# A change to a kernel

A Trainium2 kernel in raw Bass. Each change is traced through the code before it is run; then its result is given, and at the end why.

## The inputs

The reference program's inputs, by name, type and shape:

~~~text
L0_attn_hidden_states: float32 [4, 512, 512]
L0_attn_w_q_down: float32 [512, 192]
L0_attn_w_q_up_nope: float32 [192, 4096]
L0_attn_w_q_up_rope: float32 [192, 2048]
L0_attn_w_kv_down: float32 [512, 64]
L0_attn_w_k_rope: float32 [512, 64]
L0_attn_w_uk: float32 [4096, 64]
L0_attn_w_uv: float32 [4096, 64]
L0_attn_w_out: float32 [4096, 512]
L0_ffn_W_base: float32 [512, 512]
L0_ffn_b_base: float32 [512]
L0_ffn_lora_A: float32 [16, 8, 512]
L0_ffn_lora_B: float32 [16, 512, 8]
L0_ffn_router_W: float32 [16, 512]
L0_ffn_router_b: float32 [16]
L0_ffn_domain_prior: float32 [16]
L0_ffn_active: int32 [4]
~~~

## The kernel

This version passes the check below. Parts that the changes do not touch are left out, as marked.

~~~python
from contextlib import ExitStack
import numpy as np
import concourse.bass as bass
from concourse import mybir
F32 = mybir.dt.float32
F32R = mybir.dt.float32r
BF16 = mybir.dt.bfloat16
I32 = mybir.dt.int32
ALU = mybir.AluOpType
ACT = mybir.ActivationFunctionType
AX = mybir.AxisListType.X
P = 128
NB, S, D = 4, 512, 512
ST = S // P
KC = D // P
H = 32
QL, KVL, DN, DR, DV = 192, 64, 128, 64, 128
HD = KVL + DR
HALF = DR // 2
NE, R = 4, 8
NZ = NE * R
EPS_LN = 1e-5
EPS_PRIOR = 1e-12
LORA_SCALE = 16.0 / 8.0
SCORE_SCALE = float(np.float32(1.0) / np.sqrt(np.float32(DN + DR)))
MASKED = -1e30
HIGHEST = 3e38
PAIRS = H // 2
STEPS = 3 * ST
FIRST, DOWN = ST, 2 * ST
OH = D // 2
W0 = OH + NZ + NE
WB = W0 + OH
DC = QL + KVL + DR
UNITS = 5
BODY_PAIRS = 4
BODY = UNITS * BODY_PAIRS
BODIES = PAIRS // BODY_PAIRS
MEMBERS = (
    ((0, 3, 0),),
    ((1, 3, 0),),
    ((0, 2, 0), (0, 0, 384)),
    ((1, 2, 0), (1, 0, 384)),
    ((0, 1, 0), (1, 1, 256)),
)
RING = 4
T_LAG = 3
PV_SLOT = 3
HEAD_BLOCKS = 11
PT_BLOCKS = 2 * HEAD_BLOCKS
OUT_SLOT = {1: 0, 4: 1}
OUT_SLOT_TAIL = {1: 0, 2: 1}
TAIL = UNITS + 1
ACT_BANKS = (0, 2, 4)
ACT_COPIES = (1, 1, 2, 2, 3)
DVE_COPIES = (0, 1, 1, 2, 2)
_INS = ["L0_attn_hidden_states", "L0_attn_w_q_down", "L0_attn_w_q_up_nope", "L0_attn_w_q_up_rope",
        "L0_attn_w_kv_down", "L0_attn_w_k_rope", "L0_attn_w_uk", "L0_attn_w_uv", "L0_attn_w_out",
        "L0_ffn_W_base", "L0_ffn_b_base", "L0_ffn_lora_A", "L0_ffn_lora_B", "L0_ffn_router_W",
        "L0_ffn_router_b", "L0_ffn_domain_prior", "L0_ffn_active"]
def rope_tables():
    f = np.float32
    freqs = f(1.0) / f(10000.0) ** (np.arange(0, DR, 2, dtype=f) / f(DR))
    wavelengths = f(2.0 * np.pi) / freqs
    ramp = np.clip((wavelengths / f(4096.0) - f(1.0)) / f(32.0 - 1.0), f(0.0), f(1.0))
    inv_freq = freqs / (f(1.0) - ramp + ramp * f(40.0))
    angle = np.arange(S, dtype=f)[:, None] * inv_freq[None, :]
    cos = np.cos(angle).astype(f).reshape(ST, P, HALF).transpose(1, 0, 2)
    sin = np.sin(angle).astype(f).reshape(ST, P, HALF).transpose(1, 0, 2)
    return np.ascontiguousarray(cos), np.ascontiguousarray(np.stack([sin, -sin], axis=2))
def build(nc, hidden, w_q_down, w_q_up_nope, w_q_up_rope, w_kv_down, w_k_rope, w_uk, w_uv, w_out,
          W_base, b_base, lora_A, lora_B, router_W, router_b, domain_prior, active,
          rope_cos, rope_sin, out):
    with ExitStack() as ctx:
        def sem(name):
            return ctx.enter_context(nc.semaphore(name))
        sbuf_start = (nc.sbuf_base + 31) // 32 * 32
        sbuf_end = nc.sbuf_usable_end
        cursor = [sbuf_start]
        def place(name, shape, dt, at=None):
            size = int(np.prod(shape[1:])) * mybir.dt.size(dt)
            size = (size + 31) // 32 * 32
            where = cursor if at is None else at
            t = nc.alloc_sbuf_tensor_at(name, list(shape), dt, offset=where[0])
            where[0] += size
            assert where[0] <= sbuf_end, (name, where[0] - sbuf_end)
            return t
        wb_hi = place("wb_hi", [P, KC, WB], F32R)
        wb_lo = place("wb_lo", [P, KC, WB], F32R)
# ... lines 90 to 93 left out
        wq1_lo = place("wq1_lo", [P, H, HD], F32R)
        wq2 = place("wq2", [P, H, HD], F32R)
        x_sb = place("x_sb", [P, ST, D], F32)
        cq_hi = place("cq_hi", [P, 2, S], F32R)
        cq_lo = place("cq_lo", [P, 2, S], F32R)
        kT_hi = place("kT_hi", [P, S], F32R)
        kT_lo = place("kT_lo", [P, S], F32R)
        ckv = place("ckv", [P, ST, KVL], F32)
        cos_sb = place("cos_sb", [P, ST, HALF], F32)
        sin_sb = place("sin_sb", [P, ST, 2, HALF], F32)
        ident = place("ident", [P, P], F32)
        mask = place("mask", [P, S], F32)
        small = place("small", [P, 60], F32)
        def columns(at, n):
            return small[:, at:at + n]
        prior_row, three_halves = columns(9, 4), columns(0, 1)
        logit, neg_logit_max, logit_exp, logit_sum = columns(13, 4), columns(17, 1), columns(18, 4), columns(22, 1)
        inv_logit_sum, alpha = columns(23, 1), columns(24, 4)
        neg_max = columns(28, 2 * RING).rearrange("p (r m) -> p r m", m=2)
        row_sum = columns(36, 2 * RING).rearrange("p (r m) -> p r m", m=2)
        inv_sum = columns(44, 2 * RING).rearrange("p (r m) -> p r m", m=2)
        ones, eps, minus_half = columns(52, 2), columns(54, 1), columns(55, 1)
        wait_slots = small[0:1, 56:60]
        region_a = [cursor[0]]
        wo_hi = place("wo_hi", [P, PAIRS, D], F32R)
        wo_lo = place("wo_lo", [P, PAIRS, D], F32R)
        region_b0 = cursor[0]
        nope_a = place("nope_a", [P, H, DN], F32, region_a)
        nope_b = place("nope_b", [64, H, DN], F32, region_a)
        nopeT_a = [place(f"nopeT_a{i}", [P, 4, P], F32, region_a) for i in range(2)]
        nopeT_b = [place(f"nopeT_b{i}", [P, 4, 64], F32, region_a) for i in range(2)]
        uk_sb = place("uk_sb", [P, H, KVL], F32, region_a)
        rope_a = place("rope_a", [P, H, DR], F32, region_a)
        rope_bb = place("rope_bb", [P, H, DR], F32, region_a)
        assert region_a[0] <= region_b0
# ... lines 129 to 147 left out
        rb = [region_b0]
        prob = [place(f"prob{i}", [P, S], F32, rb) for i in range(RING)]
        probT = place("probT", [P, PT_BLOCKS, P], F32, rb)
        oT_hi = [place(f"oT_hi{i}", [P, S], F32R, rb) for i in range(3)]
# ... lines 152 to 167 left out
        Y = [ctx.enter_context(nc.psum_tensor(f"Y{i}", [P, 2, 512], F32)) for i in range(2)]
        XZ = [ctx.enter_context(nc.psum_tensor(f"XZ{i}", [P, 2, 512], F32)) for i in range(2)]
        X, Z = [xz[:, 0, :] for xz in XZ], [xz[:, 1, :] for xz in XZ]
# ... lines 171 to 175 left out
        def f32(t):
            return t.bitcast(F32)
# ... lines 178 to 194 left out
        GATHERED = 5 * NE + 1
        def loop(eng, start, end):
            return nc.Fori(start, end, engines=(eng.engine,), hint_back_edge=True)
        def rounds(eng, n, body):
            body(0)
            with loop(eng, 1, n) as i:
                body(i)
        def pipelined(eng, opening, body, between):
            opening()
            body(0)
            between()
            with loop(eng, 1, G4 // 2 - 1) as i:
                body(i)
            body(G4 // 2 - 1)
        def final(g):
            return isinstance(g, int) and g == G4 - 1
        def first(i):
            return isinstance(i, int) and i == 0
        with nc.Block() as block:
# ... lines 214 to 278 left out
                def rotary_hi():
                    act.wait_ge(rope_in, 48)
                    nc.scalar.activation(wq2[:, :, KVL:HD], rope_bb[:], ACT.Copy)
                    nc.scalar.activation(wq1_hi[:, :, KVL:HD], rope_a[:], ACT.Copy).then_inc(rope_hi_set, 1)
                def nopeTa_copy(g, j):
                    act.wait_ge(nopeT_ps, g + 1)
                    nc.scalar.activation(nopeT_a[j][:], nopeTa_ps[j].rearrange("p (h q) -> p h q", h=4),
                                         ACT.Copy).then_inc(nopeTa_set, 1)
# ... lines 287 to 319 left out
                def transpose_nope(g, j):
                    for h in range(4):
                        nc.tensor.transpose(nopeTa_ps[j][:, h * P:(h + 1) * P],
                                            nope_a[:, 4 * g + h, :], ident[:])
                    for h in range(4):
                        last = nc.tensor.transpose(nopeTb_ps[j][:, h * 64:(h + 1) * 64],
                                                   nope_b[:, 4 * g + h, :],
                                                   ident[0:64, 0:64])
                    last.then_inc(nopeT_ps, 1)
# ... lines 329 to 366 left out
            def _(dve):
# ... lines 368 to 374 left out
                def rotary_lo():
                    dve.wait_ge(rope_hi_set, 1)
                    nc.vector.tensor_tensor(wq2[64:P, :, KVL:HD], rope_bb[64:P, :, :], f32(wq2[64:P, :, KVL:HD]), ALU.subtract)
                def nopeTb_copy(g, j):
                    dve.wait_ge(nopeT_ps, g + 1)
                    nc.vector.tensor_copy(nopeT_b[j][:], nopeTb_ps[j][:, 0:256].rearrange("p (h q) -> p h q", h=4)
                                          ).then_inc(nopeTb_set, 1)
# ... lines 382 to 401 left out
                last.then_inc(up_filled, 1)
                nc.vector.tensor_scalar(prior_raw[:], prior_raw[:], EPS_PRIOR, None, ALU.add).then_inc(prior_eps, 1)
                for t in range(ST):
                    dve.wait_ge(x_in[t], 16)
# ... lines 406 to 434 left out
        y_ps, y_added = sem("y_ps"), sem("y_added")
        GROUPS_0, GROUPS = 1 + ST, 3 + ST
        def banks_of(s, opening=False):
            if opening:
                return (Y[1], XZ[1])[s % 2]
            if s >= DOWN:
                return (Y[0], XZ[1])[s % 2]
            return (XZ[1], Y[1], Y[0])[s % 3]
        def attention(b, slot_work, tail):
            for u in range(BODY):
                slot_work(0, u)
            with loop(b[1], 1, BODIES - 1) as g:
                for u in range(BODY):
                    slot_work(g, u)
            for u in range(BODY + tail):
                slot_work(BODIES - 1, u)
        def known(g, u, least):
            return not isinstance(g, int) or BODY * g + u >= least
        def within(g, u, most):
            return not isinstance(g, int) or BODY * g + u <= most
        def output_group(g, p):
            return (BODY_PAIRS // 2) * g + (p - 3 - (p + 1) % 2) // 2
        def output_rows(u):
            p, k = u // UNITS, u % UNITS
            slots = OUT_SLOT if u < BODY else OUT_SLOT_TAIL
            return 2 * ((p + 1) % 2) + slots[k] if k in slots else None
        def oT_buffer(q):
            return 2 if q % 2 else (q // 2) % 2
        def probT_unit(v):
            k = v % UNITS
            if k == UNITS - 1:
                return probT[:].rearrange("p (h s) q -> p h s q", h=2)[:, :, 2:6:3, :]
            at = HEAD_BLOCKS * (k % 2) + k // 2
            return probT[:, at:at + 10:3, :]
        def bank_unit(v):
            if v % UNITS == UNITS - 1:
                return probT_ps[v % 2].rearrange("p (h s q) -> p h s q", h=2, s=2)
            return probT_ps[v % 2].rearrange("p (s q) -> p s q", s=4)
        def copy_probT(eng, do, b, g, v):
            pair = 16 * b + BODY_PAIRS * g + v // UNITS
            eng.wait_ge(probT_done, 80 * b + BODY * g + v + 1)
            if known(g, v, UNITS):
                eng.wait_ge(pv_done, pair)
            if eng.engine == nc.scalar.engine:
                do.activation(probT_unit(v), bank_unit(v), ACT.Copy).then_inc(probT_by_act, 1)
            else:
                do.tensor_copy(probT_unit(v), bank_unit(v)).then_inc(probT_by_dve, 1)
        SLOTS = UNITS * PAIRS
        LAST_PAIR = PAIRS - 1
        with nc.Block() as block:
            @block.sync
            def _(sp):
                def sequence(b, last):
                    if not last:
                        sp.wait_ge(scores_ps, SLOTS * (b + 1))
                        for t in range(ST):
                            sp.dma_start(x_next[:, t, :], hidden[bass.ds(b + 1, 1), t * P:(t + 1) * P, :]
                                         .rearrange("a p d -> (a p) d")).then_inc(x_in[t], 16)
                    for t in range(ST):
                        sp.wait_ge(x_updated, 8 * b + 4 + t + 1)
                        sp.dma_start(out[bass.ds(b, 1), t * P:(t + 1) * P, :].rearrange("a p d -> (a p) d"),
                                     x_sb[:, t, :]).then_inc(x_out[t], 16)
                def load_out(i):
                    for j in range(2):
                        g = 2 * i + j
                        if not first(i):
                            sp.wait_ge(outw_ps, g - 1)
                        rows = bass.ds(g * (4 * DV), 4 * DV)
# ... lines 503 to 507 left out
                with loop(sp, 0, NB - 1) as b:
                    sequence(b, False)
                sequence(NB - 1, True)
                for t in range(ST):
                    sp.wait_ge(x_out[t], 16 * NB)
            @block.gpsimd
            def _(pool):
                def z_constants():
                    for i in range(2):
                        pad = ident[:, 0:2 * (63 - NZ)].rearrange("p (a z) -> p a z", a=2)
                        nc.gpsimd.tensor_tensor(za[i][:, :, NZ + 1:64], pad, pad, ALU.subtract)
                        nc.gpsimd.tensor_tensor(za[i][:, :, NZ], ones, ones, ALU.mult)
                        last = nc.gpsimd.tensor_tensor(zT_lo[i][:], ident[:], ident[:], ALU.subtract)
                    last.then_inc(z_static, 1)
                def rough_deviations(group, s, n):
                    pool.wait_ge(var_set, group + 1)
                    nc.gpsimd.tensor_tensor(var_eps[:, s:s + n], moments[:, s:s + n, 1],
                                            eps.broadcast_to([P, n]), ALU.add).then_inc(eps_added, 1)
                    pool.wait_ge(eps_added, group + 1)
                    nc.gpsimd.tensor_tensor(rough[:, s:s + n], var_eps[:, s:s + n],
                                            minus_half.broadcast_to([P, n]), ALU.pow).then_inc(rough_set, 1)
                def down_deviations(b, s):
                    d, at = 4 * (b + 1) + s - DOWN, slice(s, s + 1)
# ... lines 531 to 536 left out
                    pool.wait_ge(down_newton_set, 4 * d + 2)
                    nc.gpsimd.tensor_tensor(newton[:, at], newton[:, at], minus_half, ALU.mult).then_inc(down_newton_set, 1)
                    pool.wait_ge(down_newton_set, 4 * d + 3)
                    nc.gpsimd.tensor_tensor(newton[:, at], newton[:, at], three_halves, ALU.add).then_inc(down_newton_set, 1)
                    pool.wait_ge(down_newton_set, 4 * d + 4)
                    nc.gpsimd.tensor_tensor(rstd[:, at], newton[:, at], rough[:, at], ALU.mult).then_inc(down_rstd_set, 1)
                def halves(b, n, half):
                    m = 32 * b + 2 * n + half
                    pool.wait_ge(q_rot_set, m + 1)
                    rot = q_tok[:, :, :, KVL:HD].rearrange("p t h (k f) -> p (t h) k f", k=2)
                    nc.gpsimd.tensor_tensor(rot, rot, q_sin[:, :, ::-1, :], ALU.add).then_inc(q_tok_set, 1)
                def steps(b, start, end):
                    group = GROUPS_0 + GROUPS * b
                    if end > FIRST:
                        rough_deviations(group if start == 0 else 0, FIRST, ST)
                    if start == 0:
                        rough_deviations(group + (1 if end > FIRST else 0), 0, 2)
                        pool.wait_ge(y_ps, 32 * b + 29)
                    z_constants()
                    if start == 0:
                        rough_deviations(group + (2 if end > FIRST else 1), 2, 2)
                    if end > DOWN:
                        for t in range(ST):
                            down_deviations(b, DOWN + t)
                        for half in range(2):
                            halves(b + 1, 0, half)
                def attend(b):
                    def work(g, u):
                        if u % UNITS in (0, 2) and within(g, u, UNITS * LAST_PAIR - 1):
                            halves(b, BODY_PAIRS * g + u // UNITS + 1, (u % UNITS) // 2)
                        if within(g, u, SLOTS - 1):
                            n = 80 * b + BODY * g + u
                            pool.wait_ge(inv_sum_set, n + 1)
                            for m, (_, i, c) in enumerate(MEMBERS[u % UNITS]):
                                w = (i + 1) * P
                                last = nc.gpsimd.tensor_tensor(prob[u % RING][:, c:c + w], prob[u % RING][:, c:c + w],
                                                               inv_sum[:, u % RING, m:m + 1].broadcast_to([P, w]),
                                                               ALU.mult)
                            last.then_inc(prob_scaled, 1)
                    attention((b, pool), work, 0)
# ... lines 577 to 583 left out
            def _(pe):
                def transpose_x(b, s):
                    pe.wait_ge(xn_set, 12 * b + 8 + s + 1)
                    for c in range(KC):
                        last = nc.tensor.transpose(X[0][:, c * P:(c + 1) * P],
                                                   xn[s % 2][:, c * P:(c + 1) * P], ident[:])
                    last.then_inc(xT_ps, 1)
# ... lines 591 to 607 left out
                def ffn_products(b, s, half):
                    a, z = ((0, W0), (W0, WB))[half]
                    for c in range(KC):
                        for j, (xt, w) in enumerate(((xT_hi, wb_hi), (xT_hi, wb_lo), (xT_lo, wb_hi))):
                            last = nc.tensor.matmul(banks_of(s, first(b + 1))[:, half, 0:z - a], xt[s % 2][:, c, :], w[:, c, a:z],
                                                    start=(c == 0 and j == 0), stop=(c == KC - 1 and j == 2))
                    if half == 0:
                        last.then_inc(z_ps, 1)
                def down_products(b, s, half):
                    for c in (2 * half, 2 * half + 1):
                        for j, (xt, w) in enumerate(((xT_hi, wd_hi), (xT_hi, wd_lo), (xT_lo, wd_hi))):
                            last = nc.tensor.matmul(banks_of(s, first(b + 1))[:, 0, 0:DC], xt[s % 2][:, c, :], w[:, c, :],
                                                    start=(c == 0 and j == 0), stop=(c == KC - 1 and j == 2))
                    if half:
                        last.then_inc(down_ps, 1)
                def transpose_z(b, s):
                    pe.wait_ge(za_set, 8 * b + 4 + s + 1)
                    nc.tensor.transpose(Z[0][:, 0:P], za[s % 2][:].rearrange("p a z -> p (a z)"),
                                        ident[:]).then_inc(zT_ps, 1)
# ... lines 627 to 636 left out
                def transpose_down(b, s):
                    d = 4 * (b + 1) + s - DOWN
                    pe.wait_ge(down_set, d + 1)
                    pe.wait_ge(k_rot_set, d + 1)
                    for a in range(3):
                        last = nc.tensor.transpose(banks_of(s, first(b + 1))[:, 1, a * P:(a + 1) * P], down[s % 2][:, a, :], ident[:])
                    last.then_inc(ckT_ps, 1)
# ... lines 644 to 653 left out
                def steps(b, start, end):
                    transpose_x(b, start)
                    for s in range(start, end):
                        products = ffn_products if s < DOWN else down_products
                        wait_for_products(b, s, start)
                        products(b, s, 0)
                        if s > start:
                            (transpose_z if s <= DOWN else transpose_down)(b, s - 1)
                        if s + 1 < end:
                            transpose_x(b, s + 1)
                        if start == FIRST:
                            fold_output(s - FIRST)
                        products(b, s, 1)
                        if start < s <= DOWN:
                            lora(b, s - 1)
                    if end == FIRST:
                        transpose_z(b, end - 1)
                        lora(b, end - 1)
                    else:
                        pe.wait_ge(x_updated, 8 * b + 4 + DOWN)
                        if start == FIRST:
                            pe.wait_ge(ckT_hi, ST - 1)
                            pe.wait_ge(ckT_lo, ST - 1)
                        q_products(b + 1, 0, 0, True)
                        transpose_down(b, end - 1)
                        q_transposes(b + 1, 0, 0, True)
                        pe.wait_ge(ckT_hi, 4 * (b + 2))
                        pe.wait_ge(ckT_lo, 4 * (b + 2))
                        q_products(b + 1, 0, 1, False)
                        q_transposes(b + 1, 0, 1, False)
                def q_products(b, n, half, opening):
                    m = 32 * b + 2 * n + half
                    if not opening:
                        pe.wait_ge(q_lat_set, m)
                        pe.wait_ge(q_rot_set, m)
                    cols = [w[:, bass.ds(2 * n, 2), :].rearrange("p h r -> p (h r)") for w in (wq1_hi, wq1_lo, wq2)]
                    for tt in range(2):
                        rows = slice((2 * half + tt) * P, (2 * half + tt + 1) * P)
                        parts = ((cq_hi[:, 0, rows], cols[0]), (cq_hi[:, 0, rows], cols[1]), (cq_lo[:, 0, rows], cols[0]),
                                 (cq_hi[:, 1, rows], cols[2]), (cq_lo[:, 1, rows], cols[2]))
                        for j, (c, w) in enumerate(parts):
                            last = nc.tensor.matmul(q_ps[:, tt * 256:(tt + 1) * 256], c, w, start=(j == 0), stop=(j == 4))
                    last.then_inc(q_done, 1)
                def q_transposes(b, n, half, opening):
                    m = 32 * b + 2 * n + half
                    pe.wait_ge(q_tok_set, m + 1)
                    pe.wait_ge(q_lat_set, m + 1)
                    if not opening:
                        pe.wait_ge(qT_hi_set, m)
                        pe.wait_ge(qT_lo_set, m)
                    for h in range(2):
                        for tt in range(2):
                            last = nc.tensor.transpose(qT_ps[:, (2 * h + tt) * P:(2 * h + tt + 1) * P],
                                                       q_tok[:, tt, h, :], ident[:])
                    last.then_inc(qT_done, 1)
# ... lines 709 to 725 left out
                def bank_copies(b, g, v):
                    pair = 16 * b + BODY_PAIRS * g + v // UNITS
                    return 3 * pair + ACT_COPIES[v % UNITS], 2 * pair + DVE_COPIES[v % UNITS]
                def transpose_probs(b, g, v):
                    pe.wait_ge(prob_scaled, 80 * b + BODY * g + v + 1)
                    if known(g, v, 2):
                        by_act, by_dve = bank_copies(b, g, v - 2)
                        if (v - 2) % UNITS in ACT_BANKS:
                            pe.wait_ge(probT_by_act, by_act)
                        else:
                            pe.wait_ge(probT_by_dve, by_dve)
                    for h, i, c in MEMBERS[v % UNITS]:
                        for j in range(i + 1):
                            at = slice(c + j * P, c + (j + 1) * P)
                            last = nc.tensor.transpose(probT_ps[v % 2][:, at], prob[v % RING][:, at], ident[:])
                    last.then_inc(probT_done, 1)
                def pv(b, g, p):
                    pair = 16 * b + BODY_PAIRS * g + p
                    by_act, by_dve = bank_copies(b, g, UNITS * p + UNITS - 1)
                    pe.wait_ge(probT_by_act, by_act)
                    pe.wait_ge(probT_by_dve, by_dve)
                    if known(g, UNITS * p, UNITS):
                        pe.wait_ge(oT_hi_set, pair)
                        pe.wait_ge(oT_lo_set, pair)
                    runs = ((0, 0, 3, 0), (0, 10, 1, 3), (1, 3, 3, 0), (2, 6, 2, 0), (3, 9, 1, 0))
                    for j, at, n, column in runs:
                        for h in range(2):
                            last = nc.tensor.matmul(o_ps[64 * h:64 * h + 64, column * P:(column + n) * P], ckv[:, j, :],
                                                    probT[:, HEAD_BLOCKS * h + at:HEAD_BLOCKS * h + at + n, :]
                                                    .rearrange("p s q -> p (s q)"), start=(j == 0 and column == 0),
                                                    stop=(j == 3 or column == 3), tile_position=(0, 64 * h),
                                                    skip_group_check=True)
                    last.then_inc(pv_done, 1)
                def output(b, g, p, t):
                    two = output_group(g, p)
                    first_pair = 2 * output_group(0, p)
                    n = 32 * b + 4 * two + t
                    if t == 0:
                        pe.wait_ge(oT_hi_set, 16 * b + 2 * two + 2)
                        pe.wait_ge(oT_lo_set, 16 * b + 2 * two + 2)
                    if not (isinstance(two, int) and two == 0 and t == 0):
                        pe.wait_ge(y_added, n)
                    for k in range(2):
                        last = output_products(two, oT_buffer(first_pair + k), t, k, out_ps)
                    last.then_inc(y_ps, 1)
                def output_products(two, buffer, t, k, bank):
                    rows = slice((ST - 1 - t) * P, (ST - t) * P)
                    w_hi, w_lo = (w[:, bass.ds(2 * two + k, 1), :].rearrange("p a o -> p (a o)") for w in (wo_hi, wo_lo))
                    for j, (o, w) in enumerate(((oT_hi, w_hi), (oT_hi, w_lo), (oT_lo, w_hi))):
                        last = nc.tensor.matmul(bank, o[buffer][:, rows], w, start=(k == 0 and j == 0),
                                                stop=(k == 1 and j == 2))
                    return last
                def last_outputs(b):
                    two = PAIRS // 2 - 1
                    pe.wait_ge(y_added, 32 * b + 4 * two)
                    pe.wait_ge(oT_hi_set, 16 * b + PAIRS - 1)
                    pe.wait_ge(oT_lo_set, 16 * b + PAIRS - 1)
                    for t in range(ST - 1):
                        output_products(two, oT_buffer(PAIRS - 2), t, 0, last_out_ps[t])
                    pe.wait_ge(oT_hi_set, 16 * b + PAIRS)
                    pe.wait_ge(oT_lo_set, 16 * b + PAIRS)
                    for t in range(ST):
                        if t == ST - 1:
                            output_products(two, oT_buffer(PAIRS - 2), t, 0, last_out_ps[t])
                        output_products(two, oT_buffer(PAIRS - 1), t, 1, last_out_ps[t]).then_inc(y_ps, 1)
                def attend(b):
                    def work(g, u):
                        k, p = u % UNITS, u // UNITS
                        if within(g, u, SLOTS - 1):
                            scores(b, g, u)
                        queries = within(g, u, UNITS * LAST_PAIR - 1)
                        n = BODY_PAIRS * g + p + 1
                        if k in (0, 2) and queries:
                            q_products(b, n, k // 2, False)
                        if k == PV_SLOT and known(g, u, UNITS):
                            pv(b, g, p - 1)
                        if known(g, u, T_LAG) and within(g, u, SLOTS - 1 + T_LAG):
                            transpose_probs(b, g, u - T_LAG)
                        if k in (1, 3) and queries:
                            q_transposes(b, n, k // 2, False)
                        if output_rows(u) is not None and known(g, u, 3 * UNITS):
                            output(b, g, p, output_rows(u))
                    attention((b, pe), work, TAIL)
                    last_outputs(b)
                steps(-1, FIRST, STEPS)
                with loop(pe, 0, NB - 1) as b:
                    attend(b)
                    steps(b, 0, STEPS)
                attend(NB - 1)
                steps(NB - 1, 0, FIRST)
            @block.scalar
            def _(act):
                def xT_high(b, s):
                    act.wait_ge(xT_ps, 12 * b + 8 + s + 1)
                    nc.scalar.activation(xT_hi[s % 2][:].rearrange("p c q -> p (c q)"), X[0],
                                         ACT.Copy).then_inc(xT_hi_set, 1)
                def z_high(b, s):
                    act.wait_ge(zT_ps, 8 * b + 4 + s + 1)
                    nc.scalar.activation(zT_hi[s % 2][:], Z[0][:, 0:P], ACT.Copy).then_inc(zT_hi_set, 1)
                def gate_exponentials(b, s):
                    act.wait_ge(max_set, 8 * b + 4 + s + 1)
                    nc.scalar.activation(logit_exp, logit, ACT.Exp, bias=neg_logit_max, scale=1.0,
                                         accum_out=logit_sum).then_inc(logit_exp_set, 1)
                def down_copies(b, s):
                    t, d = s - DOWN, 4 * (b + 1) + s - DOWN
                    act.wait_ge(k_cos_set, d + 1)
                    flat, bank = down[s % 2][:].rearrange("p a r -> p (a r)"), banks_of(s, first(b + 1))[:, 0, :]
                    nc.scalar.activation(flat[:, 0:QL], bank[:, 0:QL], ACT.Copy)
                    nc.scalar.activation(flat[:, QL:2 * P + KVL], bank[:, P:QL + KVL], ACT.Copy)
                    nc.scalar.activation(ckv[:, t, :], bank[:, QL:QL + KVL], ACT.Copy).then_inc(down_set, 1)
                def ckT_high(b, s):
                    bank = banks_of(s, first(b + 1))[:, 1, :]
                    rows = slice((s - DOWN) * P, (s - DOWN + 1) * P)
                    act.wait_ge(ckT_ps, 4 * (b + 1) + s - DOWN + 1)
                    nc.scalar.activation(cq_hi[:, :, rows], bank[:, 0:2 * P].rearrange("p (a q) -> p a q", a=2), ACT.Copy)
                    nc.scalar.activation(kT_hi[:, rows], bank[:, 2 * P:3 * P], ACT.Copy,
                                         scale=SCORE_SCALE).then_inc(ckT_hi, 1)
                def output_hi(g):
                    act.wait_ge(outw_ps, g + 1)
                    nc.scalar.activation(wo_hi[:, 2 * g:2 * g + 2, :], Y[0][:], ACT.Copy).then_inc(outw_hi, 1)
                def steps(b, start, end):
                    xT_high(b, start)
                    for s in range(start, end):
                        if s > start:
                            (z_high if s <= DOWN else ckT_high)(b, s - 1)
                        if s < DOWN:
                            gate_exponentials(b, s)
                        if s + 1 < end:
                            xT_high(b, s + 1)
                        if start == FIRST:
                            output_hi(s - FIRST)
                        if s >= DOWN:
                            down_copies(b, s)
                    if end == FIRST:
                        z_high(b, end - 1)
                    else:
                        q_latent(b + 1, 0, 0)
                        ckT_high(b, end - 1)
                        qT_high(b + 1, 0, 0, 0)
                        q_latent(b + 1, 0, 1)
                        qT_high(b + 1, 0, 1, 0)
                def q_latent(b, n, half):
                    m = 32 * b + 2 * n + half
                    act.wait_ge(q_rot_set, m + 1)
                    if not (isinstance(n, int) and n == 0 and half == 0):
                        act.wait_ge(qT_done, m)
                    nc.scalar.activation(q_tok[:, :, :, 0:KVL].rearrange("p t h r -> p (t h) r"),
                                         q_ps.rearrange("p (a r) -> p a r", r=HD)[:, :, 0:KVL],
                                         ACT.Copy).then_inc(q_lat_set, 1)
                def qT_high(b, n, half, par):
                    act.wait_ge(qT_done, 32 * b + 2 * n + half + 1)
                    nc.scalar.activation(qT_hi[par][:, :, half * 256:(half + 1) * 256],
                                         qT_ps.rearrange("p (h q) -> p h q", h=2), ACT.Copy).then_inc(qT_hi_set, 1)
                def oT_high(b, g, p):
                    q = p - 2
                    act.wait_ge(pv_done, 16 * b + BODY_PAIRS * g + q + 1)
                    if q % 2 == 0 and known(g, UNITS * q, 4 * UNITS):
                        act.wait_ge(y_ps, 32 * b + ST * ((BODY_PAIRS // 2) * g + q // 2 - 1))
                    elif q % 2 == 1 and known(g, UNITS * q, 3 * UNITS):
                        act.wait_ge(y_ps, 32 * b + ST * ((BODY_PAIRS // 2) * g + q // 2))
                    nc.scalar.activation(oT_hi[oT_buffer(q)][:], o_ps, ACT.Copy).then_inc(oT_hi_set, 1)
                def attend(b):
                    def work(g, u):
                        k, p = u % UNITS, u // UNITS
                        n1 = BODY_PAIRS * g + p + 1
                        queries = within(g, u, UNITS * LAST_PAIR - 1)
                        if k == 0 and known(g, u, 2 * UNITS):
                            oT_high(b, g, p)
                        if k in (2, 4) and queries:
                            qT_high(b, n1, k // 2 - 1, (p + 1) % 2)
                        if k in (1, 3) and queries:
                            q_latent(b, n1, k // 2)
                        if within(g, u, SLOTS - 1):
                            n = 80 * b + BODY * g + u
                            act.wait_ge(neg_max_set, n + 1)
                            if known(g, u, RING):
                                act.wait_ge(probT_done, n - RING + 1)
                            for m, (_, i, c) in enumerate(MEMBERS[k]):
                                w = (i + 1) * P
                                last = nc.scalar.activation(prob[u % RING][:, c:c + w], score_ps[u % 2][:, c:c + w],
                                                            ACT.Exp, bias=neg_max[:, u % RING, m:m + 1], scale=-1.0,
                                                            accum_out=row_sum[:, u % RING, m:m + 1])
                            last.then_inc(prob_set, 1)
                        v = u - T_LAG
                        if known(g, u, T_LAG) and within(g, u, SLOTS - 1 + T_LAG) and v % UNITS in ACT_BANKS:
                            copy_probT(act, nc.scalar, b, g, v)
                    attention((b, act), work, TAIL)
                steps(-1, FIRST, STEPS)
                with loop(act, 0, NB - 1) as b:
                    attend(b)
                    steps(b, 0, STEPS)
                attend(NB - 1)
                steps(NB - 1, 0, FIRST)
            @block.vector
            def _(dve):
                def source(b, s):
                    return x_next if FIRST <= s < DOWN and not first(b + 1) else x_sb
                def row_stats(b, s, before=None):
                    if before is not None:
                        dve.wait_ge(stats_set, before)
                    if FIRST <= s < DOWN:
                        dve.wait_ge(x_in[s - FIRST], 16 * (b + 2))
                    nc.vector.bn_stats(stats[:, s % ST, :], source(b, s)[:, s % ST, :]).then_inc(stats_set, 1)
                def row_moments(s):
                    return nc.vector.bn_aggr(moments[:, s, :], stats[:, s % ST, :])
                def deviations(group, s, n, roughs):
                    at = slice(s, s + n)
# ... lines 933 to 941 left out
                def norm(b, s, start):
                    if s >= start + 2:
                        dve.wait_ge(xT_ps, 12 * b + 8 + s - 1)
                    nc.vector.tensor_scalar(xn[s % 2][:], source(b, s)[:, s % ST, :], moments[:, s, 0:1],
                                            rstd[:, s:s + 1], ALU.subtract, ALU.mult).then_inc(xn_set, 1)
                def xT_low(b, s, stats_count=None):
                    dve.wait_ge(xT_hi_set, 12 * b + 8 + s + 1)
                    if stats_count is not None:
                        dve.wait_ge(stats_set, stats_count)
                    nc.vector.tensor_tensor(xT_lo[s % 2][:].rearrange("p c q -> p (c q)"), X[0],
                                            f32(xT_hi[s % 2][:]).rearrange("p c q -> p (c q)"),
                                            ALU.subtract).then_inc(xT_lo_set, 1)
                def gate_logits(b, s):
                    f = 8 * b + 4 + s
                    dve.wait_ge(z_ps, f + 1)
                    nc.vector.tensor_tensor(logit, banks_of(s, first(b + 1))[:, 0, OH + NZ:W0], prior_row, ALU.add).then_inc(logit_set, 1)
                    dve.wait_ge(logit_set, f + 1)
                    nc.vector.reduce_max(neg_logit_max, logit, AX, negate=True).then_inc(max_set, 1)
# ... lines 960 to 977 left out
                def z_low(b, s):
                    dve.wait_ge(zT_hi_set, 8 * b + 4 + s + 1)
                    nc.vector.tensor_tensor(zT_lo[s % 2][0:64, :], Z[0][0:64, 0:P], f32(zT_hi[s % 2][0:64, :]),
                                            ALU.subtract).then_inc(zT_lo_set, 1)
                def update_rows(b, s):
                    if FIRST <= s and not first(b + 1):
                        dve.wait_ge(x_out[s - FIRST], 16 * (b + 1))
                    dve.wait_ge(y_done, 8 * b + 4 + s + 1)
                    old, new = (x[:, s % ST, :].rearrange("p (a o) -> p a o", a=2) for x in (source(b, s), x_sb))
                    nc.vector.scalar_tensor_tensor(out=new, in0=banks_of(s, first(b + 1))[:, :, 0:OH], scalar=0.5, in1=old,
                                                   op0=ALU.mult, op1=ALU.add).then_inc(x_updated, 1)
# ... lines 989 to 1009 left out
                def output_lo(g):
                    dve.wait_ge(outw_hi, g + 1)
                    nc.vector.tensor_tensor(wo_lo[:, 2 * g:2 * g + 2, :], Y[0][:], f32(wo_hi[:, 2 * g:2 * g + 2, :]),
                                            ALU.subtract).then_inc(outw_lo, 1)
                def steps(b, start, end):
# ... lines 1015 to 1068 left out
                    else:
# ... lines 1070 to 1073 left out
                        qT_low(b + 1, 0, 1, 0)
                def q_rotary(b, n, half):
                    m = 32 * b + 2 * n + half
                    dve.wait_ge(q_done, m + 1)
                    if not (isinstance(n, int) and n == 0 and half == 0):
                        dve.wait_ge(qT_done, m)
                    for tt in range(2):
                        t = 2 * half + tt
                        q = q_ps[:, tt * 256:(tt + 1) * 256].rearrange("p (h r) -> p h r", h=2)[:, :, KVL:HD] \
                            .rearrange("p h (k f) -> p h k f", k=2)
                        nc.vector.tensor_tensor(q_tok[:, tt, :, KVL:HD].rearrange("p h (k f) -> p h k f", k=2), q,
                                                cos_sb[:, t, :].unsqueeze(1).unsqueeze(1).broadcast_to([P, 2, 2, HALF]),
                                                ALU.mult)
                        last = nc.vector.tensor_tensor(q_sin[:, 2 * tt:2 * tt + 2, :, :], q,
                                                       sin_sb[:, t, :, :].unsqueeze(1).broadcast_to([P, 2, 2, HALF]),
                                                       ALU.mult)
                    last.then_inc(q_rot_set, 1)
                def qT_low(b, n, half, par):
                    dve.wait_ge(qT_hi_set, 32 * b + 2 * n + half + 1)
                    at = slice(half * 256, (half + 1) * 256)
                    nc.vector.tensor_tensor(qT_lo[par][:, :, at], qT_ps.rearrange("p (h q) -> p h q", h=2),
                                            f32(qT_hi[par][:, :, at]), ALU.subtract).then_inc(qT_lo_set, 1)
                def inverse_sums(b, g, v):
                    n = 80 * b + BODY * g + v
                    dve.wait_ge(prob_set, n + 1)
                    k = len(MEMBERS[v % UNITS])
                    nc.vector.reciprocal(inv_sum[:, v % RING, 0:k], row_sum[:, v % RING, 0:k]).then_inc(inv_sum_set, 1)
                def add_output(b, two, t, bank=out_ps):
                    dve.wait_ge(y_ps, 32 * b + 4 * two + t + 1)
                    nc.vector.tensor_tensor(x_sb[:, t, :], bank, x_sb[:, t, :], ALU.add).then_inc(y_added, 1)
                def last_outputs(b, more):
                    count = 12 * b + 8 + (ST if more else 0)
                    for t in range(ST):
                        if t in (1, 2):
                            dve.wait_ge(stats_set, count + t)
                        add_output(b, PAIRS // 2 - 1, t, last_out_ps[t])
                        if t in (1, 2):
                            done = row_moments(t - 1)
                            if t == 2:
                                done.then_inc(var_set, 1)
                        if t < 2:
                            dve.wait_ge(y_added, 32 * b + 29 + t)
                            row_stats(b, t)
                    deviations(1 + 3 * b, 0, 2, GROUPS_0 + GROUPS * b + (2 if more else 1))
                def next_stats(b):
                    count = 12 * b + 8
                    for s in range(FIRST, DOWN):
                        row_stats(b, s, count + s - FIRST if s > FIRST else None)
                        if s > FIRST:
                            row_moments(s - 1)
                    dve.wait_ge(stats_set, count + ST)
                def attend(b, more):
                    def work(g, u):
                        k, p = u % UNITS, u // UNITS
                        last_slot = first(BODIES - 1 - g) and u == BODY + TAIL - 1
                        if last_slot and more:
                            next_stats(b)
                        n1 = BODY_PAIRS * g + p + 1
                        queries = within(g, u, UNITS * LAST_PAIR - 1)
                        if within(g, u, SLOTS - 1):
                            dve.wait_ge(scores_ps, 80 * b + BODY * g + u + 1)
                            nc.vector.memset(wait_slots[:, u % RING:u % RING + 1], 0.0)
                            for m, (_, i, c) in enumerate(MEMBERS[k]):
                                w = (i + 1) * P
                                bank = score_ps[u % 2][:, c:c + w]
                                last = nc.vector.tensor_tensor_reduce(bank, bank, mask[:, S - w:S], -1.0, HIGHEST,
                                                                      ALU.add, ALU.min, neg_max[:, u % RING, m:m + 1])
                            last.then_inc(neg_max_set, 1)
                        if known(g, u, 1) and within(g, u, SLOTS):
                            inverse_sums(b, g, u - 1)
                        if k in (2, 4) and queries:
                            qT_low(b, n1, k // 2 - 1, (p + 1) % 2)
                        if k in (0, 2) and queries:
                            q_rotary(b, n1, k // 2)
                        if k == 0 and known(g, u, 2 * UNITS):
                            dve.wait_ge(oT_hi_set, 16 * b + BODY_PAIRS * g + p - 1)
                            nc.vector.tensor_tensor(oT_lo[oT_buffer(p - 2)][:], o_ps, f32(oT_hi[oT_buffer(p - 2)][:]),
                                                    ALU.subtract).then_inc(oT_lo_set, 1)
                        if last_slot and more:
                            row_moments(DOWN - 1).then_inc(var_set, 1)
                        v = u - T_LAG
                        if known(g, u, T_LAG) and within(g, u, SLOTS - 1 + T_LAG) and v % UNITS not in ACT_BANKS:
                            copy_probT(dve, nc.vector, b, g, v)
                        if output_rows(u) is not None and known(g, u, 3 * UNITS):
                            add_output(b, output_group(g, p), output_rows(u))
                    attention((b, dve), work, TAIL)
                dve.wait_ge(mask_set, 1)
                steps(-1, FIRST, STEPS)
                with loop(dve, 0, NB - 1) as b:
                    attend(b, True)
                    last_outputs(b, True)
                    steps(b, 0, STEPS)
                attend(NB - 1, False)
                last_outputs(NB - 1, False)
                steps(NB - 1, 0, FIRST)
def kernel(**inputs):
    import numpy as _np
    import concourse.bacc as _bacc
    from concourse import mybir as _mybir
    from concourse.bass_utils import run_bass_kernel_spmd as _run
    nc = _bacc.Bacc("TRN2", target_bir_lowering=False, num_devices=1, dynamic_dma_scratch_size=4096)
    arrays, args = {}, []
    for name in _INS:
        a = _np.ascontiguousarray(inputs[name])
        arrays[f"in_{name}_dram"] = a
        args.append(nc.dram_tensor(f"in_{name}_dram", a.shape, _mybir.dt.from_np(a.dtype), kind="ExternalInput").ap())
    for name, a in zip(("rope_cos", "rope_sin"), rope_tables()):
        arrays[f"in_{name}_dram"] = a
        args.append(nc.dram_tensor(f"in_{name}_dram", a.shape, F32, kind="ExternalInput").ap())
    args.append(nc.dram_tensor("out_0_dram", (NB, S, D), F32, kind="ExternalOutput").ap())
    build(nc, *args)
    r = _run(nc, [arrays], core_ids=[0])
    return r.results[0]["out_0_dram"]
~~~

## The check

Each version is built for the chip and then run in the instruction-level simulator with its race detector on. The run must end, and the outputs must be finite and agree with the reference within bounds. A version can fail by a data race, a semaphore race, a deadlock, NaN or inf, wrong values, a read of memory that it has not written, or a refusal by the build. The simulator fills memory that was never written with NaN and refuses most reads of bytes that still belong to an earlier tile.

## Change 1, to the kernel above

~~~diff
--- before.py
+++ after.py
@@ -43,13 +43,13 @@
     ((1, 2, 0), (1, 0, 384)),
     ((0, 1, 0), (1, 1, 256)),
 )
-RING = 4
-T_LAG = 3
-PV_SLOT = 3
+RING = 5
+T_LAGS = {0: (3,), 2: (4, 3), 4: (4, 3)}
+PV_SLOT, PV_SLOT_TAIL = 4, 3
 HEAD_BLOCKS = 11
 PT_BLOCKS = 2 * HEAD_BLOCKS
-OUT_SLOT = {1: 0, 4: 1}
-OUT_SLOT_TAIL = {1: 0, 2: 1}
+OUT_SLOT = {1: 0, 3: 1}
+OUT_SLOT_TAIL = {0: 0, 1: 1}
 TAIL = UNITS + 1
 ACT_BANKS = (0, 2, 4)
 ACT_COPIES = (1, 1, 2, 2, 3)
@@ -103,17 +103,17 @@
         sin_sb = place("sin_sb", [P, ST, 2, HALF], F32)
         ident = place("ident", [P, P], F32)
         mask = place("mask", [P, S], F32)
-        small = place("small", [P, 60], F32)
+        small = place("small", [P, 67], F32)
         def columns(at, n):
             return small[:, at:at + n]
         prior_row, three_halves = columns(9, 4), columns(0, 1)
         logit, neg_logit_max, logit_exp, logit_sum = columns(13, 4), columns(17, 1), columns(18, 4), columns(22, 1)
         inv_logit_sum, alpha = columns(23, 1), columns(24, 4)
         neg_max = columns(28, 2 * RING).rearrange("p (r m) -> p r m", m=2)
-        row_sum = columns(36, 2 * RING).rearrange("p (r m) -> p r m", m=2)
-        inv_sum = columns(44, 2 * RING).rearrange("p (r m) -> p r m", m=2)
-        ones, eps, minus_half = columns(52, 2), columns(54, 1), columns(55, 1)
-        wait_slots = small[0:1, 56:60]
+        row_sum = columns(38, 2 * RING).rearrange("p (r m) -> p r m", m=2)
+        inv_sum = columns(48, 2 * RING).rearrange("p (r m) -> p r m", m=2)
+        ones, eps, minus_half = columns(58, 2), columns(60, 1), columns(61, 1)
+        wait_slots = small[0:1, 62:67]
         region_a = [cursor[0]]
         wo_hi = place("wo_hi", [P, PAIRS, D], F32R)
         wo_lo = place("wo_lo", [P, PAIRS, D], F32R)
@@ -458,6 +458,9 @@
             p, k = u // UNITS, u % UNITS
             slots = OUT_SLOT if u < BODY else OUT_SLOT_TAIL
             return 2 * ((p + 1) % 2) + slots[k] if k in slots else None
+        def ready_units(g, u):
+            return [u - lag for lag in T_LAGS.get(u % UNITS, ())
+                    if known(g, u, lag) and within(g, u - lag, SLOTS - 1)]
         def oT_buffer(q):
             return 2 if q % 2 else (q // 2) % 2
         def probT_unit(v):
@@ -780,12 +783,12 @@
                     pe.wait_ge(y_added, 32 * b + 4 * two)
                     pe.wait_ge(oT_hi_set, 16 * b + PAIRS - 1)
                     pe.wait_ge(oT_lo_set, 16 * b + PAIRS - 1)
-                    for t in range(ST - 1):
+                    for t in (1, 2):
                         output_products(two, oT_buffer(PAIRS - 2), t, 0, last_out_ps[t])
                     pe.wait_ge(oT_hi_set, 16 * b + PAIRS)
                     pe.wait_ge(oT_lo_set, 16 * b + PAIRS)
                     for t in range(ST):
-                        if t == ST - 1:
+                        if t in (0, ST - 1):
                             output_products(two, oT_buffer(PAIRS - 2), t, 0, last_out_ps[t])
                         output_products(two, oT_buffer(PAIRS - 1), t, 1, last_out_ps[t]).then_inc(y_ps, 1)
                 def attend(b):
@@ -797,14 +800,14 @@
                         n = BODY_PAIRS * g + p + 1
                         if k in (0, 2) and queries:
                             q_products(b, n, k // 2, False)
-                        if k == PV_SLOT and known(g, u, UNITS):
-                            pv(b, g, p - 1)
-                        if known(g, u, T_LAG) and within(g, u, SLOTS - 1 + T_LAG):
-                            transpose_probs(b, g, u - T_LAG)
-                        if k in (1, 3) and queries:
-                            q_transposes(b, n, k // 2, False)
                         if output_rows(u) is not None and known(g, u, 3 * UNITS):
                             output(b, g, p, output_rows(u))
+                        if k == (PV_SLOT if u < BODY else PV_SLOT_TAIL) and known(g, u, UNITS):
+                            pv(b, g, p - 1)
+                        for v in ready_units(g, u):
+                            transpose_probs(b, g, v)
+                        if k in (2, 3) and queries:
+                            q_transposes(b, n, k - 2, False)
                     attention((b, pe), work, TAIL)
                     last_outputs(b)
                 steps(-1, FIRST, STEPS)
@@ -891,8 +894,8 @@
                         queries = within(g, u, UNITS * LAST_PAIR - 1)
                         if k == 0 and known(g, u, 2 * UNITS):
                             oT_high(b, g, p)
-                        if k in (2, 4) and queries:
-                            qT_high(b, n1, k // 2 - 1, (p + 1) % 2)
+                        if k in (3, 4) and queries:
+                            qT_high(b, n1, k - 3, (p + 1) % 2)
                         if k in (1, 3) and queries:
                             q_latent(b, n1, k // 2)
                         if within(g, u, SLOTS - 1):
@@ -906,9 +909,9 @@
                                                             ACT.Exp, bias=neg_max[:, u % RING, m:m + 1], scale=-1.0,
                                                             accum_out=row_sum[:, u % RING, m:m + 1])
                             last.then_inc(prob_set, 1)
-                        v = u - T_LAG
-                        if known(g, u, T_LAG) and within(g, u, SLOTS - 1 + T_LAG) and v % UNITS in ACT_BANKS:
-                            copy_probT(act, nc.scalar, b, g, v)
+                        for v in ready_units(g, u):
+                            if v % UNITS in ACT_BANKS:
+                                copy_probT(act, nc.scalar, b, g, v)
                     attention((b, act), work, TAIL)
                 steps(-1, FIRST, STEPS)
                 with loop(act, 0, NB - 1) as b:
@@ -1141,19 +1144,19 @@
                             last.then_inc(neg_max_set, 1)
                         if known(g, u, 1) and within(g, u, SLOTS):
                             inverse_sums(b, g, u - 1)
-                        if k in (2, 4) and queries:
-                            qT_low(b, n1, k // 2 - 1, (p + 1) % 2)
-                        if k in (0, 2) and queries:
-                            q_rotary(b, n1, k // 2)
+                        if k in (3, 4) and queries:
+                            qT_low(b, n1, k - 3, (p + 1) % 2)
                         if k == 0 and known(g, u, 2 * UNITS):
                             dve.wait_ge(oT_hi_set, 16 * b + BODY_PAIRS * g + p - 1)
                             nc.vector.tensor_tensor(oT_lo[oT_buffer(p - 2)][:], o_ps, f32(oT_hi[oT_buffer(p - 2)][:]),
                                                     ALU.subtract).then_inc(oT_lo_set, 1)
+                        if k in (0, 2) and queries:
+                            q_rotary(b, n1, k // 2)
                         if last_slot and more:
                             row_moments(DOWN - 1).then_inc(var_set, 1)
-                        v = u - T_LAG
-                        if known(g, u, T_LAG) and within(g, u, SLOTS - 1 + T_LAG) and v % UNITS not in ACT_BANKS:
-                            copy_probT(dve, nc.vector, b, g, v)
+                        for v in ready_units(g, u):
+                            if v % UNITS not in ACT_BANKS:
+                                copy_probT(dve, nc.vector, b, g, v)
                         if output_rows(u) is not None and known(g, u, 3 * UNITS):
                             add_output(b, output_group(g, p), output_rows(u))
                     attention((b, dve), work, TAIL)
@@ -1171,7 +1174,7 @@
     import concourse.bacc as _bacc
     from concourse import mybir as _mybir
     from concourse.bass_utils import run_bass_kernel_spmd as _run
-    nc = _bacc.Bacc("TRN2", target_bir_lowering=False, num_devices=1, dynamic_dma_scratch_size=4096)
+    nc = _bacc.Bacc("TRN2", target_bir_lowering=False, num_devices=1, dynamic_dma_scratch_size=2048)
     arrays, args = {}, []
     for name in _INS:
         a = _np.ascontiguousarray(inputs[name])
~~~

### Trace

1. The hunks in order.
 - Constants: `RING` 4 to 5. `T_LAG` becomes `T_LAGS`. `PV_SLOT` 3 to 4, with `PV_SLOT_TAIL` 3. `OUT_SLOT` {1,4} to {1,3}. `OUT_SLOT_TAIL` {1,2} to {0,1}. `TAIL = UNITS + 1` is context and stays 6.
 - `small` 60 to 67 columns; `row_sum`, `inv_sum`, `ones`, `eps`, `minus_half` and `wait_slots` move.
 - New helper `ready_units`.
 - PE `last_outputs`: rows 1 and 2 go early, rows 0 and 3 late (`last_out_ps`, `y_ps`).
 - PE `work`: `output` moves ahead of `pv`, transposes are batched, `q_transposes` sits at k 2 and 3.
 - Act `work`: `qT_high` at k 3 and 4, copies by `ready_units`.
 - DVE `work`: `qT_low` at k 3 and 4, `q_rotary` after the oT_lo step, copies by `ready_units`.
 - `dynamic_dma_scratch_size` 4096 to 2048.

2. Do the columns of `small` collide? `neg_max` 28..37, `row_sum` 38..47, `inv_sum` 48..57, `ones` 58..59, `eps` 60, `minus_half` 61, `wait_slots` 62..66. The last index is 66 of 67, and each name still has its own columns, so the layout is disjoint.

3. Does it fit? One more `prob` buffer is 512 x 4 = 2048 bytes. `small` goes from 240 (padded to 256) to 268 (padded to 288), so 32 more. The scratch reduction is 2048. Net growth is about 32 bytes if that scratch returns to the usable range. The full total cannot be formed, because the placements after `oT_hi` are left out.

4. Does `ready_units` cover every unit once, in order? Slot 4 gives units 0 and 1; slot 5 gives 2; slot 7 gives 3 and 4; slot 9 gives 5 and 6; slot 10 gives 7. At the end (g=3, offset 60), slot 79 gives 75 and 76, slot 80 gives 77, slot 82 gives 78 and 79, and slot 84 gives lags to 80 and 81, which `within(g, u - lag, SLOTS - 1)` drops. All 80 units occur in order, so the count `80 * b + BODY * g + v + 1` on `probT_done` is right.

5. Can the exponential overwrite a live `prob` slot? Act waits `probT_done` at `n - RING + 1`, which is unit n-5 transposed, the former user of slot u % 5. For k = 3 that unit is transposed in PE slot u-1, and for k = 2 in slot u-2, both before anything that needs unit u. Body length 20 is a multiple of 5, so the looped slots agree. The wait closes it.

6. Can the batched transposes deadlock with `q_rotary`? At k=2 PE runs units u-4 (k 3) and u-3 (k 4), then `q_transposes` of half 0. DVE at k=2 waits `qT_done` for half 0 before it copies unit u-4. The transpose of u-4 waits on the DVE copy of unit u-6, made two slots after that at DVE slot u-3; the transpose of u-3 waits on the Act copy of u-5, made at Act slot u-2. Neither needs the copy that sits behind `q_rotary`, so no cycle forms. Half 0's `q_tok_set` comes from Pool slot k=0, which is earlier still.

7. Does `pv` at k=4 conflict with `probT`? `pv(p-1)` needs the copy of its fifth unit, made at slot 5p+2. Copies of pair p's first units wait `pv_done` at `pair`, and PE issues `pv` before the slot-4 transposes. `o_ps` is protected by the waits on `oT_hi_set` and `oT_lo_set`; Act and DVE copy pair p-2 at k=0. This closes.

8. The main-loop output slots: p=3 gives group 0 rows 0 and 1 at slots 16 and 18; p=4 gives rows 2 and 3 at 21 and 23. `oT_high` for pair 4 runs at slot 30 and waits `y_ps` 4, already issued at slot 23. These counts stand.

9. The tail. `attention` runs `for u in range(BODY + tail)`, so u = 20..25 with g = 3. Intended tail slots are u=20 and 21: p=4, k=0 and 1, rows 2 and 3 of `output_group(3, 4)` = 6 + 0 = 6. What does u=25 do? p = 5, k = 0. `OUT_SLOT_TAIL` contains 0, so `output_rows(25)` = 2 * (6 % 2) + 0 = 0, which `is not None`. The other test, `known(g, u, 3 * UNITS)`, gives 85 >= 15, true. No `within` stands on this line. With the earlier dictionary {1, 2}, k=0 was skipped; now it is not.

10. The extra call is `output(b, 3, 5, 0)`: `two` = 6 + (5 - 3 - 0)//2 = 7, t = 0. It waits `oT_hi_set` and `oT_lo_set` at 16b + 16. Does that hang? `pv` of pair 15 is issued at u=23; Act copies pair 15 at its u=25 and DVE subtracts at its u=25, before its own `add_output`. Its `y_added` wait is 32b + 28, all of groups 0 to 6. So it runs, multiplies pairs 14 and 15 into `out_ps`, and raises `y_ps` to 32b + 29. DVE at u=25 calls `add_output(b, 7, 0)`, waits for 32b + 29 and adds row 0 of group 7 to `x_sb`.

11. `last_outputs` still handles group 7 in full: `two = PAIRS // 2 - 1` = 7, and rows 0 to 3 each increment `y_ps`. In batch 0 these raise it to 30, 31, 32, 33. DVE `last_outputs` calls `add_output(b, 7, t, last_out_ps[t])`, whose wait is `y_ps >= 29 + t`. For t=0 the value 29 came from the extra output, so DVE reads `last_out_ps[0]` with nothing ordering it after PE's row 0 products, whose increment is the 30th.

12. Could another wait close that gap? On the DVE side, t=0 has only the `y_ps` wait. On the PE side, `last_outputs` waits `y_added` 28 and the oT counts, all met before DVE's read. Row 0's products are now among the late ones: rows 1 and 2 get their first halves first. For t=1 the wait of 30 is met by row 0's increment while row 1's second half is still being accumulated, and t=2 and t=3 are likewise one short. The bank numbers behind `last_out_ps` are left out, but PE writes and DVE reads the same named tile whatever they are. The Trainium skill's PSUM page warns that a TensorE write and a VectorE access on one bank and quadrant at once is a collision, so semaphores must separate them.

13. Further effects: group 7's row 0 is added twice, giving wrong values even without the race. `y_ps` and `y_added` rise by 33 per batch against counts of 32, so later batches' waits pass early too. Pool's `y_ps` wait at 32b + 29 is also met early.

14. Weighing: the ring, column layout, lags and query order close. The u=25 output is issued on every schedule in batch 0, and it makes DVE's reads of `last_out_ps` unordered with PE's writes. The doubled row would show in the final comparison, after the detector has seen the unordered access. Deadlock is unlikely because the stray increments only make waits easier. The forecast is a data race in PSUM.

Verdict before the run: it fails with a data race (chance of passing: 4 in 100).

### Result

The version failed with a data race.

~~~text
PsumBankConflict: PSUM bank conflict (core 0): DVE READ(Y0) and the earlier PE WRITE(Y0) both use PSUM bank 1, partitions 0-31, and nothing orders them: the earlier instruction is PE instruction #1954 and engine DVE is only synchronized with PE instructions through #1942.
Prior Instruction I-4263 :  PE Matmult out=[dt.float32@Y0_set+512:[[1024, 128], [1, 512]]] in=[dt.float32r@wo_hi_68_set+7680:[[8192, 128], [1, 512]], dt.float32r@oT_lo2_114_set+384:[[512, 128], [1, 128]]] start_tensor_calc=False stop_tensor_calc=True tile_size=(128, 128) tile_position=(0, 0)  update:S[y_ps]++1
Current Instruction I-9564 : DVE TensorTensor wait:S[y_ps]>=R[DVE_tmp_9321] out=[dt.float32@x_sb_57_set:[[2048, 128], [1, 512]]] in=[dt.float32@Y0_set+512:[[1024, 128], [1, 512]], dt.float32@x_sb_57_set:[[2048, 128], [1, 512]]] op=AluOpType.add  update:S[y_added]++1
~~~

## Trying a fix

Steps 9 to 11 found it. `wo_hi`+7680 (pair 15) and `oT_lo2`+384 (t=0) are row 0's last product, #1954, twelve matmuls after the extra output's #1942. `output_rows` must exclude u=25 for PE and DVE together; `TAIL` must stay for pair 15's copy.

~~~diff
--- before.py
+++ after.py
@@ -458,5 +458,5 @@
             p, k = u // UNITS, u % UNITS
             slots = OUT_SLOT if u < BODY else OUT_SLOT_TAIL
-            return 2 * ((p + 1) % 2) + slots[k] if k in slots else None
+            return 2 * ((p + 1) % 2) + slots[k] if k in slots and u < BODY + UNITS else None
         def ready_units(g, u):
             return [u - lag for lag in T_LAGS.get(u % UNITS, ())
~~~

Both engines skip u=25 and keep rows 2 and 3 at u=20 and 21, so attention ends at 28 and last_outputs brings 32 per batch; each wait again names its own row. The remaining risk is a second fault in the reordered tail or in left-out score waits. The late pv waits for both copy counts before last_outputs, which covers the shifted copy of unit 78. Passing is likely. Chance of passing: 85 in 100.

The patched version passed the check.

The pass confirms that the built kernel ends, shows no race and agrees with the reference; it was not run on a chip. This is a cure: `u < BODY + UNITS` takes the extra call from PE and DVE alike, while `TAIL` still lets u = 25 copy pair 15. It adds no wait and gives up no part of the change. No run tested any other hunk alone.

## Why change 1 failed

Where each increment adds 1, as on `y_ps`, a wait for at least a count tells which row is finished only if every increment that it does not count is ordered after the wait or after the increments that it counts. The extra `y_ps` increment of u = 25 comes before row 0's own increment and is ordered after neither, so it took that increment's place in the count of 29. Before the change the tail keys 1 and 2 protected these lines: u = 25 has k = 0 and was skipped, although the `output_rows` line had no upper limit. A chip would be harmed: row 0 is also added twice, and the Trainium skill's PSUM page says colliding reads mostly return wrong data.

The trace in hindsight. The forecast was right, and steps 9 to 11 decided it. Step 6 has one false count: the copy of unit u-6 is "made two slots after that", but the lag is 3, since DVE slot u-3 is three slots after u-6; its conclusion stands. Step 12 left the bank open; the message gives Y0, PSUM bank 1. Step 13's second fault, row 0 added twice, is real by the code, though no run shows its values; the patched version does not have it. Step 3 could not total the space; the version was built and run, which settles that.

To carry over. When a slot table gains a key in a software-pipelined kernel, run the tail loop to its last slot and count every call that the new key admits. Where each increment of a cumulative semaphore adds 1, one extra increment, if it can come before the increments that a wait for at least a count relies on, lets that wait pass one increment early; one ordered after them or after the wait does not harm that wait.
